# A change to a kernel

A Trainium2 kernel in raw Bass. Each change is traced through the code before it is run; then its result is given, and at the end why.

## The inputs

From the reference program:

~~~python
kernel_name = 'mk_adaln_d1_jaxref_r8_a8bb87'
~~~

The reference program's inputs, by name, type and shape:

~~~text
L0_attn_hidden_states: float32 [8, 512, 128]
L0_attn_in_proj_w: float32 [512, 128]
L0_attn_conv_w: float32 [256, 1, 4]
L0_attn_conv_b: float32 [256]
L0_attn_x_proj_w: float32 [40, 256]
L0_attn_dt_w: float32 [256, 8]
L0_attn_dt_b: float32 [256]
L0_attn_A_log: float32 [256, 16]
L0_attn_D: float32 [256]
L0_attn_out_proj_w: float32 [128, 256]
L0_ffn_router_w: float32 [128, 8]
L0_ffn_router_b: float32 [8]
L0_ffn_sw1: float32 [128, 256]
L0_ffn_sb1: float32 [256]
L0_ffn_sw2: float32 [256, 128]
L0_ffn_sb2: float32 [128]
L0_ffn_rw1: float32 [8, 128, 256]
L0_ffn_rb1: float32 [8, 256]
L0_ffn_rw2: float32 [8, 256, 128]
L0_ffn_rb2: float32 [8, 128]
L0_c: float32 [8, 128]
L0_wmod: float32 [128, 768]
~~~

## The kernel

This version passes the check below. Parts that the changes do not touch are left out, as marked.

~~~python
from contextlib import ExitStack
import concourse.bass as bass
from concourse import mybir
F32 = mybir.dt.float32
ALU = mybir.AluOpType
ACT = mybir.ActivationFunctionType
AX = mybir.AxisListType
B, L, DM = 8, 512, 128
DI = 2 * DM
NS = 16
R = 8
KC = 4
E, H = 8, 256
P = 128
NT = L // P
Q = DI // P
HQ = H // P
NG = 4
NC = NS // NG
CH = NC * Q
M_UP = (E + 1) * HQ
EPS = 1e-5
GATE_MIN = 0.25
STATE_RING = 4
DECAY_RING = 4
BC_RING = 2
POOL_INPUT_CHUNKS = (1, 4, 6)
ROW_RB1, ROW_SB1, ROW_CONVB, ROW_DTB, ROW_D, ROWS = 0, 16, 18, 20, 22, 24
SA, CA, GA, SB, CB, GB = range(6)
class Batch:
    def __init__(self, index, parity):
        self.i = index
        self.p = parity
def adaln_mamba_moe_kernel(nc, x, in_proj_w, conv_w, conv_b, x_proj_w, dt_w, dt_b, a_log, d_skip,
                           out_proj_w, router_w, router_b, sw1, sb1, sw2, sb2, rw1, rb1, rw2, rb2,
                           cond, wmod, out):
    bc_dram = nc.dram_tensor("bc_rows", [B, 2 * NS, L], F32).ap()
    gate_dram = nc.dram_tensor("gate_rows", [B, 2 * DM], F32).ap()
    with ExitStack() as ctx:
        def sb(name, shape, dtype=F32):
            return ctx.enter_context(nc.sbuf_tensor(name, shape, dtype))
        def sem(name):
            return ctx.enter_context(nc.semaphore(name))
# ... lines 44 to 58 left out
        before = sb("before", [P, E, E], mybir.dt.bfloat16)
# ... lines 60 to 108 left out
        psum = ctx.enter_context(nc.psum_tensor("psum", [P, 8, 512], F32))
        Y = (psum[:, 0, :], psum[:, 1, :])
        WORK = (psum[:, 2, :], psum[:, 3, :])
        WIDE = psum[:, 4:6, :].rearrange("p a c -> p (a c)")
        OUTP = psum[:, 6, :]
        G_ROWS = psum[:, 6:8, :].rearrange("p a c -> p (a c)")
        MISC = psum[:, 7, :]
# ... lines 116 to 147 left out
        sp_exp = sem("softplus_exp")
# ... lines 149 to 187 left out
        def chunks_after(b, c):
            return b.i * CH + (c + 1)
        pool_inputs = len(POOL_INPUT_CHUNKS)
        dve_inputs = CH - pool_inputs
        def inputs_after(b, c):
            if c in POOL_INPUT_CHUNKS:
                return input_pool, b.i * pool_inputs + POOL_INPUT_CHUNKS.index(c) + 1
            return input_dve, b.i * dve_inputs + len([k for k in range(c + 1)
                                                      if k not in POOL_INPUT_CHUNKS])
        CONSTS = 8
        SET_LOADS = 22 * 16
        def pipeline(eng, slots):
            slots(None, None, None, Batch(0, 0))
            slots(None, None, Batch(0, 0), Batch(1, 1))
            slots(Batch(0, 0), None, Batch(1, 1), Batch(2, 0))
            slots(Batch(1, 1), Batch(0, 0), Batch(2, 0), Batch(3, 1))
            with eng.Fori(2, B - 3, 2) as i:
                slots(Batch(i, 0), Batch(i - 1, 1), Batch(i + 1, 1), Batch(i + 2, 0))
                slots(Batch(i + 1, 1), Batch(i, 0), Batch(i + 2, 0), Batch(i + 3, 1))
            slots(Batch(B - 2, 0), Batch(B - 3, 1), Batch(B - 1, 1), None)
            slots(Batch(B - 1, 1), Batch(B - 2, 0), None, None)
            slots(None, Batch(B - 1, 1), None, None)
# ... lines 210 to 243 left out
            def load_bc(b, pair):
                if not (isinstance(b.i, int) and b.i * NC + pair < BC_RING):
                    sp.wait_ge(read_done, b.i * CH + Q * (pair - BC_RING + 1))
                for which in range(2):
                    src = bc_dram[b.i, which * NS + pair * NG:which * NS + (pair + 1) * NG, :]
                    sp.dma_start(bc[:, pair % BC_RING, which, :, :].rearrange("p n t -> p (n t)"),
                                 src.rearrange("n t -> (n t)").partition_broadcast(P)
                                 ).then_inc(bc_in[pair % BC_RING], 16)
            def slots(b, a, n, m):
                if m and not (isinstance(m.i, int) and m.i == 0):
                    sp.wait_ge(xT_done, m.i)
                    sp.dma_start(x_sb[:, :, :],
                                 x[m.i].rearrange("(t p) d -> p t d", p=P)).then_inc(x_in, 16)
                if b:
                    load_bc(b, 2)
                if n:
                    sp.wait_ge(bcdt_done, n.i + 1)
                    sp.dma_start(bc_dram[n.i], bcdt[0:2 * NS, :]).then_inc(bc_stored, 16)
                if b:
                    load_bc(b, 3)
                if n:
                    sp.wait_ge(bc_stored, n.i * 16 + 16)
                    load_bc(n, 0)
                if a:
                    sp.wait_ge(out_done, a.i + 1)
                    sp.dma_start(out[a.i].rearrange("(t p) d -> p t d", p=P),
                                 out_sb[:, :, :]).then_inc(out_stored, 16)
                if b:
                    sp.dma_start(x1[:, :, :],
                                 x[b.i].rearrange("(t p) d -> p t d", p=P)).then_inc(x1_in, 16)
                    sp.dma_start(gates[:, :, :].rearrange("p g d -> p (g d)"),
                                 gate_dram[b.i].partition_broadcast(P)).then_inc(x1_in, 16)
                if n:
                    load_bc(n, 1)
            pipeline(sp, slots)
            sp.wait_ge(out_stored, 16 * B)
        @block.gpsimd
        def _(pool):
            pool.memset(ident[:, :], 0.0).then_inc(const_made, 1)
            pool.memset(before[:, :, :], 1.0).then_inc(const_made, 1)
            pool.memset(minus_half, -0.5).then_inc(const_made, 1)
            pool.memset(eps_tile, EPS).then_inc(const_made, 1)
            pool.memset(dt_raw, 0.0).then_inc(const_made, 1)
            pool.memset(w9[:, :, :], 1.0).then_inc(const_made, 1)
            pool.wait_ge(const_made, 6)
            pool.affine_select(out=ident[:, :], in_=ident[:, :], pattern=[[-1, P]],
                               compare_op=ALU.not_equal, fill=1.0, base=0,
                               channel_multiplier=1).then_inc(const_made, 1)
            pool.affine_select(out=before[:, :, :], in_=before[:, :, :], pattern=[[1, E], [-1, E]],
                               compare_op=ALU.is_gt, fill=0.0, base=0,
                               channel_multiplier=0).then_inc(const_made, 1)
            def make_rstd(which, stats, eps_added, done, b):
                pool.wait_ge(stats, b.i + 1)
                pool.tensor_tensor(rstd[:, which, :], mean_var[:, which, :, 1], eps_tile,
                                   ALU.add).then_inc(eps_added, 1)
                pool.wait_ge(eps_added, b.i + 1)
                pool.tensor_tensor(rstd[:, which, :], rstd[:, which, :], minus_half,
                                   ALU.pow).then_inc(done, 1)
            def scan_input(b, c):
                if c in POOL_INPUT_CHUNKS:
                    pair, q = c // Q, c % Q
                    if c == POOL_INPUT_CHUNKS[0]:
                        pool.wait_ge(du_done, b.i + 1)
                    pool.wait_ge(bc_in[pair % BC_RING], b.i * 64 + 32 * (pair // BC_RING + 1))
                    if not (isinstance(b.i, int) and b.i == 0 and c < STATE_RING):
                        pool.wait_ge(yacc_done, chunks_after(b, c - STATE_RING))
                    pool.tensor_tensor(state[:, c % STATE_RING, :, :], bc[:, pair % BC_RING, 0, :, :],
                                       du[:, b.p, q:q + 1, :].broadcast_to([P, NG, L]),
                                       ALU.mult).then_inc(input_pool, 1)
            def readout(b, c):
                pair = c // Q
                pool.wait_ge(scan_done, chunks_after(b, c))
                pool.tensor_tensor(state[:, c % STATE_RING, :, :], state[:, c % STATE_RING, :, :],
                                   bc[:, pair % BC_RING, 1, :, :], ALU.mult).then_inc(read_done, 1)
            def delta_x(n):
                pool.wait_ge(delta_done, Q * n.i + Q)
                pool.wait_ge(xproj_done, n.i + 1)
                pool.wait_ge(skip_done, Q * n.i + Q)
                pool.tensor_tensor(du[:, n.p, :, :], du[:, n.p, :, :], delta[:, n.p, :, :],
                                   ALU.mult).then_inc(du_done, 1)
            pool.wait_ge(setup_done, 1)
            def slots(b, a, n, m):
                for c in range(CH):
                    if b:
                        if c == 0:
                            scan_input(b, 0)
                        if c + 1 < CH:
                            scan_input(b, c + 1)
                        readout(b, c)
                    if a and c == 1:
                        make_rstd(1, stats2_done, rstd2_eps, rstd2_done, a)
                    if m and c == 3:
                        make_rstd(0, stats_done, rstd_eps, rstd_done, m)
                    if n and c == 4:
                        delta_x(n)
            pipeline(pool, slots)
        @block.tensor
        def _(pe):
            pe.wait_ge(const_made, CONSTS)
            pe.wait_ge(w_in, SET_LOADS)
            pe.wait_ge(raw_ready, 1)
            for q in range(Q):
                for k in range(KC):
                    nc.tensor.transpose(psum[:, q, k * P:(k + 1) * P], conv_in_raw[:, q, k, :],
                                        ident[:, :])
            for q in range(Q):
                nc.tensor.transpose(psum[:, 2, q * P:(q + 1) * P], in_raw[:, Q + q, :], ident[:, :])
                nc.tensor.transpose(psum[:, 3, q * 64:q * 64 + 2 * NS + R],
                                    xp_raw[:, q * P:(q + 1) * P], ident[0:2 * NS + R, 0:2 * NS + R])
                nc.tensor.transpose(psum[:, 4, q * P:(q + 1) * P], out_raw[:, q * P:(q + 1) * P],
                                    ident[:, :])
                nc.tensor.transpose(psum[0:2 * NS + R, 5, q * P:(q + 1) * P], dt_raw[:, q, :],
                                    ident[:, :])
            nc.tensor.transpose(psum[:, 6, 0:ROWS], vec_raw, ident[0:ROWS, 0:ROWS])
            nc.tensor.transpose(psum[:, 7, 448:448 + B], cond_raw,
                                ident[0:B, 0:B]).then_inc(set_mm, 1)
            pe.wait_ge(cond_silu, 1)
            for j, chunk in enumerate((SA, CA, SB, CB)):
                nc.tensor.matmul(psum[:, 7, j * B:(j + 1) * B], wmod_sb[:, chunk * DM:(chunk + 1) * DM],
                                 condT, start=True, stop=True)
            for j, chunk in enumerate((GA, GB)):
                last = nc.tensor.matmul(psum[0:B, 7, 128 + j * DM:128 + (j + 1) * DM], condT,
                                        wmod_sb[:, chunk * DM:(chunk + 1) * DM], start=True, stop=True)
            last.then_inc(set_mm, 1)
            pe.wait_ge(setup_done, 1)
            def y_start(b):
                if not (isinstance(b.i, int) and b.i == 0):
                    pe.wait_ge(gT_done, b.i)
                pe.wait_ge(skip_done, Q * b.i + Q)
                for q in range(Q):
                    for t in range(NT):
                        last = nc.tensor.matmul(Y[q][:, t * P:(t + 1) * P],
                                                skip[:, q, t * P:(t + 1) * P], ident[:, :],
                                                start=(t == 0), stop=False, is_transpose=True,
                                                skip_group_check=True)
                last.then_inc(skip_acc, 1)
            def y_add(b, c):
                q = c % Q
                pe.wait_ge(read_done, chunks_after(b, c))
                for s in range(NG):
                    for t in range(NT):
                        last = nc.tensor.matmul(Y[q][:, t * P:(t + 1) * P],
                                                state[:, c % STATE_RING, s, t * P:(t + 1) * P],
                                                ident[:, :], start=False,
                                                stop=(c >= CH - Q and s == NG - 1),
                                                is_transpose=True, skip_group_check=True)
                last.then_inc(yacc_done, 1)
            def x_transpose(m, n, a):
                pe.wait_ge(xhat_done, m.i + 1)
                if a:
                    pe.wait_ge(w9T_done, a.i + 1)
                elif n:
                    pe.wait_ge(bcdt_done, n.i + 1)
                for t in range(NT):
                    last = nc.tensor.transpose(MISC[:, t * P:(t + 1) * P], x_sb[:, t, :], ident[:, :])
                last.then_inc(xT_done, 1)
            def conv_in(n, q):
                if q == 0:
                    pe.wait_ge(h_done, n.i + 1)
                    if not (isinstance(n.i, int) and n.i < 3):
                        pe.wait_ge(gelu_done, M_UP * (n.i - 2))
                    elif n.i > 0:
                        pe.wait_ge(xb_done, Q * n.i)
                for k in range(KC):
                    last = nc.tensor.matmul(WORK[q], conv_in_wT[:, q, k, :], h_sb[:, k:k + L],
                                            start=(k == 0), stop=(k == KC - 1))
                last.then_inc(conv_done, 1)
            def z_proj(n, a):
                if a and not (isinstance(a.i, int) and a.i == 0):
                    pe.wait_ge(mixmul_done, 2 * NT * a.i)
                elif n.i > 0:
                    pe.wait_ge(delta_done, Q * n.i)
                for t in range(NT):
                    last = nc.tensor.matmul(WIDE[:, t * DI:(t + 1) * DI],
                                            h_sb[:, KC - 1 + t * P:KC - 1 + (t + 1) * P],
                                            z_wT[:, :], start=True, stop=True)
                last.then_inc(z_done, 1)
            def x_proj(n, a):
                pe.wait_ge(xb_done, Q * n.i + Q)
                if a:
                    pe.wait_ge(g_done, a.i + 1)
                for q in range(Q):
                    last = nc.tensor.matmul(MISC[0:2 * NS + R, :], xp_wT[:, q, :], du[:, n.p, q, :],
                                            start=(q == 0), stop=(q == Q - 1))
                last.then_inc(xproj_done, 1)
            def dt_proj(n):
                pe.wait_ge(bcdt_done, n.i + 1)
                pe.wait_ge(zs_done, 2 * n.i + 2)
                for q in range(Q):
                    nc.tensor.matmul(WIDE[:, q * L:(q + 1) * L], dt_wT[2 * NS:2 * NS + R, q, :],
                                     bcdt[2 * NS:2 * NS + R, :], start=True,
                                     stop=True).then_inc(dt_done, 1)
# ... lines 436 to 448 left out
            def out_proj(a):
                pe.wait_ge(g_done, a.i + 1)
                for t in range(NT):
                    for q in range(Q):
                        last = nc.tensor.matmul(OUTP[:, t * DM:(t + 1) * DM],
                                                g_soft[:, q, t * P:(t + 1) * P], out_wT[:, q, :],
                                                start=(q == 0), stop=(q == Q - 1))
                last.then_inc(oproj_done, 1)
            def x1_transpose(a, n):
                pe.wait_ge(xhat2_done, a.i + 1)
                if n:
                    pe.wait_ge(bcdt_done, n.i + 1)
                for t in range(NT):
                    last = nc.tensor.transpose(MISC[:, t * P:(t + 1) * P], xhat2[:, t, :], ident[:, :])
                last.then_inc(x1T_done, 1)
            def router(a):
                pe.wait_ge(h2_done, a.i + 1)
                for t in range(NT):
                    last = nc.tensor.matmul(MISC[:, t * E:(t + 1) * E], h2[:, t * P:(t + 1) * P],
                                            router_sb[:, :], start=True, stop=True)
                last.then_inc(router_mm, 1)
            def up(a, n, m):
                if m == 0:
                    pe.wait_ge(h2_done, a.i + 1)
                if m >= 2:
                    pe.wait_ge(gelu_done, M_UP * a.i + m - 1)
                elif n:
                    pe.wait_ge(xb_done, Q * n.i + m + 1)
                elif not (isinstance(a.i, int) and a.i == 0):
                    pe.wait_ge(gelu_done, M_UP * a.i)
                nc.tensor.matmul(WORK[m % 2], up_w[:, m // HQ, (m % HQ) * P:(m % HQ + 1) * P],
                                 h2[:, :], start=True, stop=True).then_inc(up_done, 1)
            def weights_transpose(a):
                pe.wait_ge(w9_done, a.i + 1)
                pe.wait_ge(lg_step, 3 * a.i + 1)
                for t in range(NT):
                    last = nc.tensor.transpose(MISC[0:E + 1, t * P:(t + 1) * P], w9[:, t, :],
                                               ident[:, :])
                last.then_inc(w9T_mm, 1)
            def down(a, n, t):
                ts = slice(t * P, (t + 1) * P)
                if t == 0:
                    pe.wait_ge(gelu_done, M_UP * a.i + M_UP)
                    pe.wait_ge(w9T_done, a.i + 1)
                    pe.wait_ge(gated_done, a.i + 1)
                    if n:
                        pe.wait_ge(delta_done, Q * n.i + Q)
                for q in range(HQ):
                    nc.tensor.matmul(OUTP[:, ts], h1[:, E * HQ + q, ts], down_w[:, E, q, :],
                                     start=(q == 0), stop=False)
                nc.tensor.matmul(OUTP[:, ts], w9T[:, ts], down_bias[:, :], start=False, stop=True)
                for half in range(2):
                    if t > 0:
                        pe.wait_ge(mixmul_done, 2 * NT * a.i + 2 * t - 1 + half)
                    elif not n:
                        pe.wait_ge(mixmul_done, 2 * NT * a.i)
                    for e in range(half * E // 2, (half + 1) * E // 2):
                        for q in range(HQ):
                            last = nc.tensor.matmul(WIDE[:, e * DM:(e + 1) * DM],
                                                    h1[:, e * HQ + q, ts], down_w[:, e, q, :],
                                                    start=(q == 0), stop=(q == HQ - 1))
                    last.then_inc(down_done, 1)
            def slots(b, a, n, m):
                if n:
                    conv_in(n, 0)
                if a:
                    y_add(a, CH - 1)
                if n:
                    conv_in(n, 1)
                    z_proj(n, a)
                if b:
                    y_start(b)
                if a:
                    g_transpose(a, n)
                if b:
                    y_add(b, 0)
                if n:
                    x_proj(n, a)
                if a:
                    out_proj(a)
                if n:
                    dt_proj(n)
                if b:
                    y_add(b, 1)
                if a:
                    x1_transpose(a, n)
                if b:
                    y_add(b, 2)
                if a:
                    router(a)
                for k in range(M_UP):
                    if a:
                        up(a, n, k)
                        if k == 10:
                            weights_transpose(a)
                    if b and k == 8:
                        y_add(b, 3)
                    if b and k == 14:
                        y_add(b, 4)
                for t in range(NT):
                    if a:
                        down(a, n, t)
                    if b and t == 0:
                        y_add(b, 5)
                    if m and t == 1:
                        x_transpose(m, n, a)
                    if b and t == 2:
                        y_add(b, 6)
            pipeline(pe, slots)
        @block.scalar
        def _(act):
            act.wait_ge(w_in, SET_LOADS)
            nc.scalar.activation(a_neg[:, :, :], a_raw, ACT.Exp).then_inc(a_exp, 1)
            act.wait_ge(set_mm, 1)
            nc.scalar.activation(condT, psum[:, 7, 448:448 + B], ACT.Silu).then_inc(cond_silu, 1)
            act.wait_ge(setup_done, 1)
            def decays(b, c):
                pair, q = c // Q, c % Q
                r = c % DECAY_RING
                if c == 0:
                    act.wait_ge(delta_done, Q * b.i + Q)
                if not (isinstance(b.i, int) and b.i == 0 and c < DECAY_RING):
                    act.wait_ge(scan_done, chunks_after(b, c - DECAY_RING))
                for s in range(NG):
                    k = pair * NG + s
                    last = nc.scalar.activation(decay[:, r, s, 1:L], delta[:, b.p, q, 1:L], ACT.Exp,
                                                scale=a_neg[:, q, k:k + 1])
                last.then_inc(decay_done, 1)
            def h_rows(n):
                act.wait_ge(xT_done, n.i + 1)
                if not (isinstance(n.i, int) and n.i == 0):
                    act.wait_ge(z_done, n.i)
                nc.scalar.activation(h_sb[:, KC - 1:KC - 1 + L], MISC, ACT.Identity,
                                     scale=modT[:, 1, bass.ds(n.i, 1)],
                                     bias=modT[:, 0, bass.ds(n.i, 1)]).then_inc(h_done, 1)
            def x_silu(n):
                if not (isinstance(n.i, int) and n.i < 2):
                    act.wait_ge(scan_done, (n.i - 1) * CH)
                for q in range(Q):
                    act.wait_ge(conv_done, Q * n.i + q + 1)
                    nc.scalar.activation(du[:, n.p, q, :], WORK[q], ACT.Silu,
                                         bias=vec[:, ROW_CONVB + q:ROW_CONVB + q + 1]
                                         ).then_inc(xb_done, 1)
            def skip_term(n):
                if not (isinstance(n.i, int) and n.i == 0):
                    act.wait_ge(skip_acc, n.i)
                for q in range(Q):
                    act.wait_ge(xb_done, Q * n.i + q + 1)
                    nc.scalar.activation(skip[:, q, :], du[:, n.p, q, :], ACT.Identity,
                                         scale=vec[:, ROW_D + q:ROW_D + q + 1]).then_inc(skip_done, 1)
            def z_gate(n):
                act.wait_ge(z_done, n.i + 1)
                if not (isinstance(n.i, int) and n.i < 2):
                    act.wait_ge(gT_done, n.i - 1)
                zs = z_silu[:, n.p, :, :].rearrange("p t c -> p (t c)")
                for j in range(2):
                    nc.scalar.activation(zs[:, j * 512:(j + 1) * 512], WIDE[:, j * 512:(j + 1) * 512],
                                         ACT.Silu).then_inc(zs_done, 1)
            def bcdt_rows(n):
                act.wait_ge(xproj_done, n.i + 1)
                if not (isinstance(n.i, int) and n.i == 0):
                    act.wait_ge(bc_stored, n.i * 16)
                    act.wait_ge(dt_done, Q * n.i)
                nc.scalar.activation(bcdt[:, :], MISC[0:2 * NS + R, :], ACT.Copy).then_inc(bcdt_done, 1)
            def softplus(n, a):
                if a:
                    act.wait_ge(oproj_done, a.i + 1)
                for q in range(Q):
                    bias = vec[:, ROW_DTB + q:ROW_DTB + q + 1]
                    act.wait_ge(dt_done, Q * n.i + q + 1)
                    nc.scalar.activation(g_soft[:, q, :], WIDE[:, q * L:(q + 1) * L], ACT.Abs,
                                         bias=bias).then_inc(sp_abs, 1)
                    nc.scalar.activation(delta[:, n.p, q, :], WIDE[:, q * L:(q + 1) * L], ACT.Relu,
                                         bias=bias).then_inc(sp_relu, 1)
                act.wait_ge(sp_abs, Q * n.i + Q)
                nc.scalar.activation(g_soft[:, :, :], g_soft[:, :, :], ACT.Exp,
                                     scale=-1.0).then_inc(sp_exp, 1)
                act.wait_ge(sp_exp, n.i + 1)
                act.wait_ge(sp_relu, Q * n.i + Q)
                nc.scalar.activation(psum[:, 4:6, :], g_soft[:, :, :], ACT.Ln,
                                     bias=1.0).then_inc(sp_ln, 1)
            def g_rows(a, n):
                act.wait_ge(g_tr, a.i + 1)
                act.wait_ge(delta_done, Q * a.i + 2 * Q if n or isinstance(a.i, int) and a.i < B - 1
                            else Q * B)
                nc.scalar.activation(g_soft[:, :, :].rearrange("p q t -> p (q t)"), G_ROWS,
                                     ACT.Copy).then_inc(g_done, 1)
            def h2_rows(a):
                act.wait_ge(x1T_done, a.i + 1)
                if not (isinstance(a.i, int) and a.i == 0):
                    act.wait_ge(up_done, M_UP * a.i)
                nc.scalar.activation(h2[:, :], MISC, ACT.Identity, scale=modT[:, 3, bass.ds(a.i, 1)],
                                     bias=modT[:, 2, bass.ds(a.i, 1)]).then_inc(h2_done, 1)
            def router_e(a):
                act.wait_ge(lg_step, 3 * a.i + 3)
                nc.scalar.activation(ex[:, :, :], lg[:, :, :], ACT.Exp).then_inc(router_exp, 1)
            def gelu(a, m):
                act.wait_ge(up_done, M_UP * a.i + m + 1)
                if m == 0 and not (isinstance(a.i, int) and a.i == 0):
                    act.wait_ge(down_done, 2 * NT * a.i)
                bias = ROW_RB1 + m
                nc.scalar.activation(h1[:, m, :], WORK[m % 2], ACT.Gelu,
                                     bias=vec[:, bias:bias + 1]).then_inc(gelu_done, 1)
            def slots(b, a, n, m):
                if n:
                    x_silu(n)
                    z_gate(n)
                    skip_term(n)
                if a:
                    g_rows(a, n)
                if b:
                    decays(b, 3)
                if n:
                    bcdt_rows(n)
                if b:
                    decays(b, 4)
                if n:
                    softplus(n, a)
                if a:
                    h2_rows(a)
                if b:
                    decays(b, 5)
                if a:
                    router_e(a)
                    for k in range(M_UP):
                        gelu(a, k)
                if b:
                    decays(b, 6)
                    decays(b, 7)
                if m:
                    h_rows(m)
                if n:
                    decays(n, 0)
                    decays(n, 1)
                    decays(n, 2)
            pipeline(act, slots)
        @block.vector
        def _(dve):
            nc.vector.memset(h_sb[:, 0:KC - 1], 0.0)
            nc.vector.memset(decay[:, :, :, 0:1], 0.0)
            dve.wait_ge(w_in, SET_LOADS)
            for q in range(Q):
                for k in range(KC):
                    last = nc.vector.tensor_scalar(conv_in_raw[:, q, k, :], in_raw[:, q, :],
                                                   conv_raw[:, q, k:k + 1], None, ALU.mult)
            last.then_inc(raw_ready, 1)
            dve.wait_ge(set_mm, 1)
            for q in range(Q):
                nc.vector.tensor_copy(conv_in_wT[:, q, :, :].rearrange("p k c -> p (k c)"),
                                      psum[:, q, :])
                nc.vector.tensor_copy(xp_wT[:, q, :], psum[:, 3, q * 64:q * 64 + 2 * NS + R])
            nc.vector.tensor_copy(z_wT[:, :], psum[:, 2, 0:DI])
            nc.vector.tensor_copy(out_wT[:, :, :].rearrange("p q d -> p (q d)"), psum[:, 4, 0:DI])
            nc.vector.tensor_copy(small_w[0:2 * NS + R, :],
                                  psum[0:2 * NS + R, 5, 0:Q * P])
            nc.vector.tensor_copy(vec[:, :], psum[:, 6, 0:ROWS])
            dve.wait_ge(a_exp, 1)
            nc.vector.tensor_scalar(a_neg[:, :, :], a_neg[:, :, :], -1.0, None, ALU.mult)
            dve.wait_ge(set_mm, 2)
            for j in range(4):
                nc.vector.tensor_scalar(modT[:, j, :], psum[:, 7, j * B:(j + 1) * B],
                                        float(j % 2), None, ALU.add)
            gate_ps = psum[0:B, 7, 128:128 + 2 * DM]
            nc.vector.tensor_scalar(gate_sign, gate_ps, 0.0, 2.0, ALU.is_ge,
                                    ALU.mult).then_inc(gate_steps, 1)
            nc.vector.tensor_scalar(gate_abs, gate_ps, -1.0, GATE_MIN, ALU.mult,
                                    ALU.max).then_inc(gate_steps, 1)
            dve.wait_ge(gate_steps, 2)
            nc.vector.tensor_tensor(gate_abs, gate_abs, gate_ps, ALU.max).then_inc(gate_steps, 1)
            dve.wait_ge(gate_steps, 3)
            nc.vector.scalar_tensor_tensor(out=gate_raw, in0=gate_sign, scalar=-1.0, in1=gate_abs,
                                           op0=ALU.add, op1=ALU.mult).then_inc(gate_steps, 1)
            dve.wait_ge(gates_stored, 16)
            nc.vector.memset(rsum, 0.0).then_inc(setup_done, 1)
            def stats(n):
                dve.wait_ge(x_in, 16 * n.i + 16)
                for t in range(NT):
                    last = nc.vector.bn_stats(bn[:, t, :], x_sb[:, t, :])
                last.then_inc(bn_done, 1)
                dve.wait_ge(bn_done, n.i + 1)
                nc.vector.memset(pace, 0.0)
                for t in range(NT):
                    last = nc.vector.bn_aggr(mean_var[:, 0, t, :], bn[:, t, :])
                last.then_inc(stats_done, 1)
            def xhat(n):
                dve.wait_ge(rstd_done, n.i + 1)
                for t in range(NT):
                    last = nc.vector.tensor_scalar(x_sb[:, t, :], x_sb[:, t, :],
                                                   mean_var[:, 0, t, 0:1], rstd[:, 0, t:t + 1],
                                                   ALU.subtract, ALU.mult)
                last.then_inc(xhat_done, 1)
            def make_delta(n):
                work = psum[:, 4:6, :]
                d = delta[:, n.p, :, :]
                dve.wait_ge(sp_ln, n.i + 1)
                nc.vector.tensor_tensor(d, d, work, ALU.add).then_inc(delta_step, 1)
                dve.wait_ge(delta_step, 3 * n.i + 1)
                nc.vector.tensor_scalar(work, g_soft[:, :, :], 1.0, 1.0, ALU.add,
                                        ALU.subtract).then_inc(delta_step, 1)
                nc.vector.tensor_tensor(d, d, g_soft[:, :, :], ALU.add).then_inc(delta_step, 1)
                dve.wait_ge(delta_step, 3 * n.i + 3)
                for q in range(Q):
                    nc.vector.tensor_tensor(delta[:, n.p, q, :], delta[:, n.p, q, :], WIDE[:, q * L:(q + 1) * L],
                                            ALU.subtract).then_inc(delta_done, 1)
            def scan_input(b, c):
                if c not in POOL_INPUT_CHUNKS:
                    pair, q = c // Q, c % Q
                    if c == 0:
                        dve.wait_ge(du_done, b.i + 1)
                    dve.wait_ge(bc_in[pair % BC_RING], b.i * 64 + 32 * (pair // BC_RING + 1))
                    if not (isinstance(b.i, int) and b.i == 0 and c < STATE_RING):
                        dve.wait_ge(yacc_done, chunks_after(b, c - STATE_RING))
                    nc.vector.tensor_tensor(state[:, c % STATE_RING, :, :],
                                            bc[:, pair % BC_RING, 0, :, :],
                                            du[:, b.p, q:q + 1, :].broadcast_to([P, NG, L]),
                                            ALU.mult).then_inc(input_dve, 1)
            def scan(b, c):
                scan_input(b, c)
                dve.wait_ge(decay_done, chunks_after(b, c))
                dve.wait_ge(*inputs_after(b, c))
                s = state[:, c % STATE_RING, :, :].rearrange("p n t -> p (n t)")
                nc.vector.tensor_tensor_scan(s, decay[:, c % DECAY_RING, :, :].rearrange(
                    "p n t -> p (n t)"), s, 0.0, ALU.mult, ALU.add).then_inc(scan_done, 1)
            def gate_y(a):
                dve.wait_ge(yacc_done, chunks_after(a, CH - 1))
                dve.wait_ge(zs_done, 2 * a.i + 2)
                if not (isinstance(a.i, int) and a.i == 0):
                    dve.wait_ge(mixsum_done, NT * a.i)
                nc.vector.tensor_tensor(
                    gT.rearrange("p t (q c) -> p q t c", q=Q),
                    psum[:, 0:2, :].rearrange("p q (t c) -> p q t c", t=NT),
                    z_silu[:, a.p, :, :].rearrange("p t (q c) -> p q t c", q=Q),
                    ALU.mult).then_inc(gT_done, 1)
            def residual(a):
                dve.wait_ge(oproj_done, a.i + 1)
                dve.wait_ge(x1_in, 32 * a.i + 32)
                if not (isinstance(a.i, int) and a.i == 0):
                    dve.wait_ge(out_stored, 16 * a.i)
                nc.vector.tensor_tensor(out_sb[:, :, :], OUTP.rearrange("p (t d) -> p t d", t=NT),
                                        gates[:, 0:1, :].broadcast_to([P, NT, DM]),
                                        ALU.mult).then_inc(gated_done, 1)
                dve.wait_ge(gated_done, a.i + 1)
                nc.vector.tensor_tensor(x1[:, :, :], x1[:, :, :], out_sb[:, :, :],
                                        ALU.add).then_inc(x1_done, 1)
                dve.wait_ge(x1_done, a.i + 1)
                for t in range(NT):
                    last = nc.vector.bn_stats(bn[:, t, :], x1[:, t, :])
                last.then_inc(bn2_done, 1)
                dve.wait_ge(bn2_done, a.i + 1)
                nc.vector.memset(pace, 0.0)
                for t in range(NT):
                    last = nc.vector.bn_aggr(mean_var[:, 1, t, :], bn[:, t, :])
                last.then_inc(stats2_done, 1)
            def x1hat(a):
                dve.wait_ge(rstd2_done, a.i + 1)
                for t in range(NT):
                    last = nc.vector.tensor_scalar(xhat2[:, t, :], x1[:, t, :],
                                                   mean_var[:, 1, t, 0:1], rstd[:, 1, t:t + 1],
                                                   ALU.subtract, ALU.mult)
                last.then_inc(xhat2_done, 1)
            def logits(a):
                dve.wait_ge(router_mm, a.i + 1)
                dve.wait_ge(g_tr, a.i + 1)
                nc.vector.tensor_tensor(lg[:, :, :], MISC[:, 0:NT * E].rearrange("p (t e) -> p t e", t=NT),
                                        router_bias[:, :].unsqueeze(1).broadcast_to([P, NT, E]),
                                        ALU.add).then_inc(lg_step, 1)
                dve.wait_ge(lg_step, 3 * a.i + 1)
                nc.vector.tensor_reduce(rmax, lg[:, :, :], AX.X, ALU.max).then_inc(lg_step, 1)
                dve.wait_ge(lg_step, 3 * a.i + 2)
                nc.vector.tensor_tensor(lg[:, :, :], lg[:, :, :],
                                        rmax.unsqueeze(2).broadcast_to([P, NT, E]),
                                        ALU.subtract).then_inc(lg_step, 1)
            def top2(a):
                k = 8 * a.i
                dve.wait_ge(router_exp, a.i + 1)
                nc.vector.tensor_reduce(rsum, ex[:, :, :], AX.X, ALU.add).then_inc(prob_step, 1)
                dve.wait_ge(prob_step, k + 1)
                nc.vector.reciprocal(rmax, rsum).then_inc(prob_step, 1)
                dve.wait_ge(prob_step, k + 2)
                nc.vector.tensor_tensor(pr[:, :, :], ex[:, :, :],
                                        rmax.unsqueeze(2).broadcast_to([P, NT, E]),
                                        ALU.mult).then_inc(prob_step, 1)
                dve.wait_ge(prob_step, k + 3)
                mine = pr[:, :, :].unsqueeze(3).broadcast_to([P, NT, E, E])
                other = pr[:, :, :].unsqueeze(2).broadcast_to([P, NT, E, E])
                nc.vector.tensor_tensor(gt_eq[:, 1, :, :, :], other, mine, ALU.is_equal
                                        ).then_inc(prob_step, 1)
                nc.vector.tensor_tensor(gt_eq[:, 0, :, :, :], other, mine, ALU.is_gt
                                        ).then_inc(prob_step, 1)
                dve.wait_ge(prob_step, k + 5)
                nc.vector.tensor_tensor(
                    gt_eq[:, 1, :, :, :], gt_eq[:, 1, :, :, :],
                    before[:, :, :].unsqueeze(1).broadcast_to([P, NT, E, E]),
                    ALU.mult).then_inc(prob_step, 1)
                dve.wait_ge(prob_step, k + 6)
                nc.vector.tensor_tensor(gt_eq[:, 0, :, :, :], gt_eq[:, 0, :, :, :],
                                        gt_eq[:, 1, :, :, :], ALU.add).then_inc(prob_step, 1)
                dve.wait_ge(prob_step, k + 7)
                nc.vector.tensor_reduce(rank[:, :, :], gt_eq[:, 0, :, :, :], AX.X,
                                        ALU.add).then_inc(prob_step, 1)
                dve.wait_ge(prob_step, k + 8)
                nc.vector.scalar_tensor_tensor(out=w9[:, :, 0:E], in0=rank[:, :, :], scalar=1.5,
                                               in1=pr[:, :, :], op0=ALU.is_lt,
                                               op1=ALU.mult).then_inc(w9_done, 1)
            def weights_out(a):
                dve.wait_ge(w9T_mm, a.i + 1)
                if not (isinstance(a.i, int) and a.i == 0):
                    dve.wait_ge(down_done, 2 * NT * a.i)
                nc.vector.tensor_copy(w9T[:, :], MISC[0:E + 1, :]).then_inc(w9T_done, 1)
            def mix_block(a, t):
                half_e = E // 2
                for half in range(2):
                    dve.wait_ge(down_done, 2 * (NT * a.i + t) + half + 1)
                    if half == 0 and t > 0:
                        dve.wait_ge(mixsum_done, NT * a.i + t)
                    es = slice(half * half_e, (half + 1) * half_e)
                    nc.vector.tensor_tensor(
                        mix[:, es, :], WIDE.rearrange("p (e d) -> p e d", e=E)[:, es, :],
                        w9[:, t, es].unsqueeze(2).broadcast_to([P, half_e, DM]),
                        ALU.mult).then_inc(mixmul_done, 1)
                dve.wait_ge(mixmul_done, 2 * (NT * a.i + t) + 2)
                nc.vector.tensor_reduce(out_sb[:, t, :], mix.rearrange("p e d -> p d e"), AX.X,
                                        ALU.add).then_inc(mixsum_done, 1)
            def finish(a):
                dve.wait_ge(mixsum_done, NT * a.i + NT)
                nc.vector.tensor_tensor(out_sb[:, :, :], out_sb[:, :, :],
                                        OUTP.rearrange("p (t d) -> p t d", t=NT),
                                        ALU.add).then_inc(fin_step, 1)
                dve.wait_ge(fin_step, 2 * a.i + 1)
                nc.vector.tensor_tensor(out_sb[:, :, :], out_sb[:, :, :],
                                        gates[:, 1:2, :].broadcast_to([P, NT, DM]),
                                        ALU.mult).then_inc(fin_step, 1)
                dve.wait_ge(fin_step, 2 * a.i + 2)
                nc.vector.tensor_tensor(out_sb[:, :, :], out_sb[:, :, :], x1[:, :, :],
                                        ALU.add).then_inc(out_done, 1)
            def slots(b, a, n, m):
                if b:
                    scan(b, 0)
                if a:
                    gate_y(a)
                if b:
                    scan(b, 1)
                if a:
                    residual(a)
                    x1hat(a)
                if b:
                    scan(b, 2)
                if n:
                    make_delta(n)
                if a:
                    logits(a)
                if b:
                    scan(b, 3)
                if a:
                    top2(a)
                if m:
                    stats(m)
                if b:
                    scan(b, 4)
                if m:
                    xhat(m)
                if a:
                    weights_out(a)
                if b:
                    scan(b, 5)
                for t in range(NT):
                    if a:
                        mix_block(a, t)
                    if b and t in (0, 2):
                        scan(b, 6 + t // 2)
                if a:
                    finish(a)
            pipeline(dve, slots)
_INS = ["L0_attn_hidden_states", "L0_attn_in_proj_w", "L0_attn_conv_w", "L0_attn_conv_b",
        "L0_attn_x_proj_w", "L0_attn_dt_w", "L0_attn_dt_b", "L0_attn_A_log", "L0_attn_D",
        "L0_attn_out_proj_w", "L0_ffn_router_w", "L0_ffn_router_b", "L0_ffn_sw1", "L0_ffn_sb1",
        "L0_ffn_sw2", "L0_ffn_sb2", "L0_ffn_rw1", "L0_ffn_rb1", "L0_ffn_rw2", "L0_ffn_rb2",
        "L0_c", "L0_wmod"]
_OUTS = [((B, L, DM), "float32")]
def kernel(**inputs):
    import numpy as _np
    import concourse.bacc as _bacc
    from concourse import mybir as _mybir
    from concourse.bass_utils import run_bass_kernel_spmd as _run
    nc = _bacc.Bacc("TRN2", target_bir_lowering=False, num_devices=1)
    arrays, args = {}, []
    for name in _INS:
        a = _np.ascontiguousarray(inputs[name])
        arrays[f"in_{name}_dram"] = a
        args.append(nc.dram_tensor(f"in_{name}_dram", a.shape, _mybir.dt.from_np(a.dtype),
                                   kind="ExternalInput").ap())
    for i, (shape, dtype) in enumerate(_OUTS):
        dt = _mybir.dt.from_np(_np.dtype(dtype))
        args.append(nc.dram_tensor(f"out_{i}_dram", shape, dt, kind="ExternalOutput").ap())
    adaln_mamba_moe_kernel(nc, *args)
    r = _run(nc, [arrays], core_ids=[0])
    return r.results[0]["out_0_dram"]
~~~

## The check

Each version is built for the chip and then run in the instruction-level simulator with its race detector on. The run must end, and the outputs must be finite and agree with the reference within bounds. A version can fail by a data race, a semaphore race, a deadlock, NaN or inf, wrong values, a read of memory that it has not written, or a refusal by the build. The simulator fills memory that was never written with NaN and refuses most reads of bytes that still belong to an earlier tile. The race detector takes semaphore waits and drains, with what follows from them, as order. Queue order serves between TensorE's matmuls and transposes, except in the row-tile case below; on another engine it does not order a compute instruction's write after an earlier compute instruction's read, whatever the distance. It also counts as data races, when nothing orders them, two engines on one PSUM bank and 32-partition quadrant, reads included; two matmuls from different row tiles of one tiling mode into one bank and quadrant; and two Pool instructions in which different Q7 cores both read or both write the same 16 partitions, the cores being counted from each operand's start partition. A wait on an engine's compute instruction covers its earlier compute instructions. Most reads of SBUF or PSUM bytes last written under another tensor's name are refused, padding included.

## Change 1, to the kernel above

~~~diff
--- before.py
+++ after.py
@@ -330,7 +330,7 @@
                         if c + 1 < CH:
                             scan_input(b, c + 1)
                         readout(b, c)
-                    if a and c == 1:
+                    if a and c == 2:
                         make_rstd(1, stats2_done, rstd2_eps, rstd2_done, a)
                     if m and c == 3:
                         make_rstd(0, stats_done, rstd_eps, rstd_done, m)
@@ -532,13 +532,13 @@
                     y_add(b, 1)
                 if a:
                     x1_transpose(a, n)
-                if b:
-                    y_add(b, 2)
                 if a:
                     router(a)
                 for k in range(M_UP):
                     if a:
                         up(a, n, k)
+                    if b and k == 1:
+                        y_add(b, 2)
                         if k == 10:
                             weights_transpose(a)
                     if b and k == 8:
@@ -610,7 +610,7 @@
                     act.wait_ge(bc_stored, n.i * 16)
                     act.wait_ge(dt_done, Q * n.i)
                 nc.scalar.activation(bcdt[:, :], MISC[0:2 * NS + R, :], ACT.Copy).then_inc(bcdt_done, 1)
-            def softplus(n, a):
+            def softplus_exp(n, a):
                 if a:
                     act.wait_ge(oproj_done, a.i + 1)
                 for q in range(Q):
@@ -623,6 +623,7 @@
                 act.wait_ge(sp_abs, Q * n.i + Q)
                 nc.scalar.activation(g_soft[:, :, :], g_soft[:, :, :], ACT.Exp,
                                      scale=-1.0).then_inc(sp_exp, 1)
+            def softplus_log(n):
                 act.wait_ge(sp_exp, n.i + 1)
                 act.wait_ge(sp_relu, Q * n.i + Q)
                 nc.scalar.activation(psum[:, 4:6, :], g_soft[:, :, :], ACT.Ln,
@@ -657,17 +658,17 @@
                 if a:
                     g_rows(a, n)
                 if b:
-                    decays(b, 3)
+                    decays(b, 4)
                 if n:
                     bcdt_rows(n)
                 if b:
-                    decays(b, 4)
-                if n:
-                    softplus(n, a)
+                    decays(b, 5)
+                if n:
+                    softplus_exp(n, a)
                 if a:
                     h2_rows(a)
-                if b:
-                    decays(b, 5)
+                if n:
+                    softplus_log(n)
                 if a:
                     router_e(a)
                     for k in range(M_UP):
@@ -681,6 +682,7 @@
                     decays(n, 0)
                     decays(n, 1)
                     decays(n, 2)
+                    decays(n, 3)
             pipeline(act, slots)
         @block.vector
         def _(dve):
@@ -888,34 +890,32 @@
                     gate_y(a)
                 if b:
                     scan(b, 1)
+                    scan(b, 2)
                 if a:
                     residual(a)
                     x1hat(a)
                 if b:
-                    scan(b, 2)
+                    scan(b, 3)
+                if a:
+                    logits(a)
                 if n:
                     make_delta(n)
                 if a:
-                    logits(a)
-                if b:
-                    scan(b, 3)
-                if a:
                     top2(a)
+                if b:
+                    scan(b, 4)
                 if m:
                     stats(m)
-                if b:
-                    scan(b, 4)
-                if m:
                     xhat(m)
                 if a:
                     weights_out(a)
                 if b:
                     scan(b, 5)
                 for t in range(NT):
+                    if b and t in (0, 2):
+                        scan(b, 6 + t // 2)
                     if a:
                         mix_block(a, t)
-                    if b and t in (0, 2):
-                        scan(b, 6 + t // 2)
                 if a:
                     finish(a)
             pipeline(dve, slots)
~~~

### Trace

1. The diff, hunk by hunk.
- Pool `slots`: `make_rstd(1, ...)` moves from c == 1 to c == 2. It touches `rstd`, `mean_var`, `stats2_done`, `rstd2_eps` and `rstd2_done`.
- PE `slots`: `y_add(b, 2)` leaves its place before `router(a)` and enters the `for k in range(M_UP)` loop at k == 1. The lines `if k == 10:` / `weights_transpose(a)` stay as context beneath it. Touched: `Y` bank 0, `MISC` bank 7, `yacc_done`, `w9T_mm`.
- ACT: `softplus` is split into `softplus_exp(n, a)` and `softplus_log(n)`. Touched: `g_soft`, `delta`, PSUM banks 4 and 5, `sp_exp`, `sp_ln`.
- ACT `slots`: decays 4 and 5 come one place earlier, `decays(n, 3)` is added at the slot's end, and `softplus_log` follows `h2_rows`.
- DVE `slots`: scans 2, 3 and 4 shift, `logits` precedes `make_delta`, `xhat` directly follows `stats`, and scans 6 and 7 precede their `mix_block`.

2. Pool hunk. Could `make_rstd(1)` at c == 2 form a cycle? It now follows `readout(b, 2)`, which waits `scan_done` for chunk 2. The new DVE order is scan 0, gate_y, scan 1, scan 2, residual, x1hat. Scan 2 therefore precedes the `rstd2_done` wait in `x1hat`, and its inputs are issued by DVE itself (2 is not in `POOL_INPUT_CHUNKS`). At Pool c == 2 the call `scan_input(b, 3)` does nothing. `stats2_done` comes from `residual`, which needs `oproj_done` and `x1_in` and no Pool work beyond c == 1. This closes.

3. PE hunk, indentation first. After the change the loop reads:
- `for k in range(M_UP):` at 16 columns;
- `if a:` at 20, with `up(a, n, k)` at 24;
- `if b and k == 1:` at 20, with `y_add(b, 2)` at 24;
- `if k == 10:` at 24, with `weights_transpose(a)` at 28.
The `if k == 10:` used to belong to `if a:`. At the same 24 columns it now belongs to `if b and k == 1:`.

4. The loop by hand. M_UP = (8 + 1) * 2 = 18, so k runs 0 to 17.
- k = 0: `up` only.
- k = 1: `up`, then with b `y_add(b, 2)`, then the test 1 == 10, which is false.
- k = 10: `up`; the test `b and k == 1` is false, so the inner test is not reached.
- k = 17: likewise.
Is `weights_transpose` called anywhere else in the PE `slots`? It is not in the `down` loop nor before the `up` loop. No PE trip issues it.

5. Who increments `w9T_mm`? The line is `last.then_inc(w9T_mm, 1)` inside `weights_transpose`. The only other printed use is the wait `dve.wait_ge(w9T_mm, a.i + 1)` in `weights_out`. `g_transpose` is partly left out; its signal, as its users show, is `g_tr`, awaited by `g_rows` and `logits`. The count of `w9T_mm` remains 0 in the printed program.

6. First trip that meets it. `pipeline` calls: the first has only m = 0; the second n = 0, m = 1; the third b = 0, n = 1, m = 2. None has `a`, so `weights_out` is skipped in all three. The fourth has b = 1, a = 0, n = 2, m = 3. There DVE reaches `weights_out(Batch(0, 0))` and waits `w9T_mm >= 1` with the count at 0. It stays there, and `w9T_done` is not incremented.
On PE, `down(a, n, 0)` waits `w9T_done >= 1`, so PE stops too, ahead of `y_add(b, 5)`. ACT's `decays(n, 0)` waits `delta_done` for batch 2, which `make_delta` may already have given, but the next slot's `g_rows` waits `g_tr` from PE. SP waits `out_done >= 1`, which `finish` would give after `weights_out`. Every engine ends blocked.

7. Could an earlier fault pre-empt that? ACT split: `softplus_exp` writes `g_soft` and increments `sp_exp`; `softplus_log` waits `sp_exp >= n.i + 1` and `sp_relu` before writing banks 4 and 5. Only `h2_rows` intervenes, reading bank 7 and writing `h2`. The function's name does not rebind the semaphore variable `sp_exp`; "softplus_exp" is only that semaphore's string name.

8. Does `h2_rows` before `softplus_log` cycle with DVE? `h2_rows` waits `x1T_done`, which needs `xhat2_done`, and `x1hat` now precedes `make_delta`, the waiter on `sp_ln`. `logits` waits `router_mm`, which needs `h2_done`, and `router` no longer stands behind `y_add(b, 2)`. `make_delta` follows. No cycle here.

9. Decay ring. For `decays(n, 3)` with n.i >= 1, `chunks_after(n, -1)` = 8 * n.i + 0, that is, all eight scans of the previous batch, so slot 3's last reader (chunk 7) is covered. For batch 0 the slot is fresh, and column 0 comes from the DVE memset. `decays(b, 4)` waits for scan 0 and `decays(b, 5)` for scan 1; of the decays, both DVE scans need only 0 and 1, from the earlier slot. Scan 3 has decay 3 from there too.

10. Banks 4 and 5. `softplus_log`'s write is followed by `make_delta` behind `sp_ln`, and `down` with n waits `delta_done` before `WIDE` is overwritten. The Trainium skill's PSUM page makes same-bank overlap of two engines an error; these waits keep ACT, DVE and PE apart.

11. State ring and `y_add(b, 2)`. It waits `read_done` for chunk 2, and Pool's `readout(b, 2)` needs scan 2 only. At k == 1, `up` waits on `xb_done` when n exists. Pool's scan input 6 waits `yacc_done` for chunk 2, later than k == 1. The order holds. `stats` then `xhat`: Pool's `make_rstd(0)` at c == 3 follows `readout(b, 3)`, and scan 3 precedes `stats`, so `rstd_done` arrives. `top2` before scan 4 waits `router_exp`, which needs only `logits`.

12. Scans 6 and 7 before their `mix_block` are not reached for the fourth call, since DVE stops at `weights_out`. In the third call, without `a`, scan 6 needs `yacc_done` for chunk 2 (given at k == 1) and scan 7 needs chunk 3 (given at k == 8), both reached by PE without `weights_transpose`.

13. Weighing. The reordering closes wherever traced. The one fault found is certain on every schedule: `weights_transpose` sits under `k == 1` and `k == 10` together, `w9T_mm` stays 0, and `weights_out` for batch 0 blocks DVE, then PE and the rest. No missing order was found before that point, and no output of batch 0 is finished. The forecast is a hang in the fourth pipeline call.

Verdict before the run: it deadlocks (chance of passing: 2 in 100).

### Result

The version deadlocked.

~~~text
DeadlockException: Deadlock detected!
simulate(): machine quiescent with 9 timeline(s) still parked — deadlock:
  The program has branches, so an instruction said to be still to come may never run.
  Core 0: DVE is stuck at I-3954 (TensorCopy, kernel.py:859): weights_transposed (Sem163) is 0 and must be >= 1. Nothing found on this core adds to it.
  Core 0: PL is stuck at I-429 (TensorTensor, kernel.py:316): scan_done (Sem141) is 13 and must be >= 14. DVE I-3960 (TensorScalarPtr, kernel.py:772) would add 1, but comes 4 instructions after I-3954, where DVE is stuck; 34 more instructions would add to it.
  Core 0: PE is stuck at I-1076 (EventSemaphore, just before kernel.py:497): weightsT_done (Sem164) is 0 and must be >= 1. DVE I-3954 (TensorCopy, kernel.py:859) would add 1, but DVE is stuck at it; 5 more instructions would add to it.
  Core 0: SP is stuck at I-119 (DMACopy, kernel.py:249): readout_done (Sem142) is 13 and must be >= 14. PL I-429 (TensorTensor, kernel.py:316) would add 1, but PL is stuck at it; 34 more instructions would add to it.
  Core 0: ACT is stuck at I-3026 (EventSemaphore, just before kernel.py:581): xT_done (Sem121) is 3 and must be >= 4. PE I-1139 (Matmult, kernel.py:398) would add 1, but comes 59 instructions after I-1076, where PE is stuck; 2 more instructions would add to it.
~~~

## Trying a fix

Step 3 found this fault. The wait `w9T_mm` in `weights_out` (weights_transposed, 0, must be >= 1) has no incrementer because `if k == 10:` fell under `if b and k == 1:`. The repair must return it to `if a:`, leaving `y_add(b, 2)` at k == 1.

~~~diff
--- before.py
+++ after.py
@@ -538,8 +538,8 @@
                     if a:
                         up(a, n, k)
+                        if k == 10:
+                            weights_transpose(a)
                     if b and k == 1:
                         y_add(b, 2)
-                        if k == 10:
-                            weights_transpose(a)
                     if b and k == 8:
                         y_add(b, 3)
~~~

PE now issues `weights_transpose(a)` once per slot with `a`, after `up` 10, so `w9T_mm` reaches a.i + 1 and `weights_out` proceeds. Its wait for `w9_done` follows `top2`, which needs nothing after k == 10. The new risk is code the hang hid: scans 6 and 7 ahead of their `mix_block`. They need `yacc_done` for chunks 2 and 3, given at k == 1 and k == 8, and decays 6 and 7 after the last `gelu`, so no cycle appears. Chance of passing: 91 in 100.

The patched version passed the check.

The run confirms that `weights_transpose(a)` under `if a:` cures the hang, and that the forecast's risk, scans 6 and 7 ahead of their `mix_block`, brought no second fault; the patched version was not run on a chip. The patch adds no wait and gives up no part of the change. The other hunks passed only together, so none is proven alone. No other printed place shows the same slip.

## Why change 1 failed

The rule is from the code: a wait needs an increment that some engine issues. Before the change, `if k == 10:` stood directly under `if a:`, so each slot with `a` made the increment that `weights_out` awaits. A chip would hang as well (not run); the Trainium skill's page on debugging hangs gives unsatisfiable semaphore waits as a usual cause.

The trace in hindsight. The forecast of a hang in the fourth call was right. Steps 3 to 6 decided it: the re-read indentation, then the missing increment.

Step 6 misplaces two blocked engines. "the next slot's `g_rows` waits `g_tr` from PE" is false: ACT stops earlier, in `h_rows` for batch 3 at `xT_done` >= 4. "SP waits `out_done >= 1`" is false: SP stops before that, in `load_bc(n, 0)` at `read_done` >= 14.

Step 11, "which needs only `logits`", is false: on ACT `router_e` also stands behind `softplus_log(n)` and `decays(b, 5)`.

Step 5 leaned on `g_transpose`, whose definition is wholly left out, not "partly"; "Nothing found on this core adds to it" settles that doubt. The patched version's pass settles the reordering for the simulator.

To carry over. When a call is moved into a loop whose following `if` lines stay as context, re-read which block each unchanged line now belongs to, and check that every awaited semaphore still has an increment that is issued.
